# Layered causal retention with MLPs, interleaved with a routed mixture of experts

A Trainium2 kernel in raw Bass, and a series of changes to it. Each change is traced through the code, then its result is given.

The kernel runs L retention layers over B = 8 sequences as a software pipeline: `steps` calls `step(l, t)` on PE, ACT and DVE, the Pool engine calls its own `step(l, t)` directly, and `at` picks which sequence is at lag 0, 1, 2 or 3. Expert tiles of 128 tokens are threaded through the same steps, 13 turns per loop pass at the places EARLY and LATE, after three turns in step(0, 7) at LATE, LATER and LAST. PE writes PSUM, ACT and DVE evacuate it, the Pool engine does part of the row normalisation, the weight switching and the scatters, and the sync engine loads tiles. In the steps `bank[4]` is shared by three users: the transposed token tile read by DVE, the transposed expert activation read by ACT, and one half of the f1 product, read by a GELU on ACT. Counting semaphores such as `pe_f1`, `G_done`, `h_done` and `xtT_done` order all of these, with wait values computed from the step and tile index.

## The inputs

The reference program's inputs, by name, type and shape:

~~~text
L0_attn_x: float32 [8, 512, 128]
L0_attn_Wkqv: float32 [4, 128, 384]
L0_attn_Wm1: float32 [4, 128, 256]
L0_attn_bm1: float32 [4, 256]
L0_attn_Wm2: float32 [4, 128, 128]
L0_attn_bm2: float32 [4, 128]
L0_attn_gn_g: float32 [4, 128]
L0_attn_gn_b: float32 [4, 128]
L0_attn_Wf1: float32 [4, 128, 256]
L0_attn_bf1: float32 [4, 256]
L0_attn_Wf2: float32 [4, 256, 128]
L0_attn_bf2: float32 [4, 128]
L0_attn_ln_g: float32 [4, 128]
L0_attn_ln_b: float32 [4, 128]
L0_ffn_gate_w: float32 [128, 8]
L0_ffn_w1: float32 [8, 128, 512]
L0_ffn_b1: float32 [8, 512]
L0_ffn_w2: float32 [8, 512, 128]
L0_ffn_b2: float32 [8, 128]
~~~

## The kernel

This version passes the check below. Parts that the changes do not touch are left out, as marked.

~~~python
import concourse.bass as bass
from concourse import mybir
from contextlib import ExitStack
def retention_moe_kernel(nc, x, Wkqv, Wm1, bm1, Wm2, bm2, gn_g, gn_b, Wf1, bf1, Wf2, bf2, ln_g, ln_b,
                         gate_w, w1, b1, w2, b2, row_floor, out):
    f32 = mybir.dt.float32
    i32 = mybir.dt.int32
    u32 = mybir.dt.uint32
    ALU = mybir.AluOpType
    ACT = mybir.ActivationFunctionType
    AX = mybir.AxisListType.X
    B, S, D = x.shape
    L = Wkqv.shape[0]
    E, FF = w1.shape[0], w1.shape[2]
    P = 128
    C = S // P
    KF = FF // P
    NT = B * C
    TOK = B * S
    SLOT_TILES = (TOK + E * (P - 1)) // P
    H1 = D + 1
    ROW = D + 2
    EPS = 1e-5
    TILE_LAG = 3
    TURN_TILES = SLOT_TILES // (L - 1)
    TILES = SLOT_TILES + TILE_LAG
    assert D == P and SLOT_TILES % (L - 1) == 0 and KF == C and TURN_TILES == 13
    x_slots = nc.dram_tensor("x_slots", [TILES * P, ROW], f32, kind="Internal").ap()
    y_rows = nc.dram_tensor("y_rows", [TOK + TILES * P, D], f32, kind="Internal").ap()
    ctx = ExitStack()
    with ctx:
        def sb(name, shape, dt=f32):
            return ctx.enter_context(nc.sbuf_tensor(name, shape, dt))
        def sem(name):
            return ctx.enter_context(nc.semaphore(name))
        pair = ctx.enter_context(nc.psum_tensor("pair", [P, 2, 512], f32))
        bank = {k: ctx.enter_context(nc.psum_tensor(f"bank{k}", [P, 512], f32)) for k in range(2, 8)}
# ... lines 38 to 52 left out
        NPAR = 9
# ... lines 54 to 103 left out
        NROWS = 10 * L
# ... lines 105 to 112 left out
        TE = NT * E
# ... lines 114 to 185 left out
        def need(eng, s, v):
            if not isinstance(v, int) or v > 0:
                eng.wait_ge(s, v)
        def alone(eng, s, v):
            eng.wait_ge(s, v)
            if not isinstance(v, int):
                eng.sem_inc(passed, 1)
        def steps(eng, step, turns, width, lag):
            for t in range(width):
                step(0, t)
            with eng.Fori(1, turns) as l:
                for t in range(width):
                    step(l, t)
            for t in range(lag):
                step(turns, t)
        def at(l, t, late, width, count):
            b, l = (t - late) % width, l + (t - late) // width
            if isinstance(l, int) and (l < 0 or l * width + b >= count):
                return None
            return l * width + b, b, l
        LB = L * B
        LAG = 3
        EARLY, LATE, LATER, LAST = range(4)
        TURNS = [[LATE] if t in (0, 3, 5) else [EARLY, LATE] for t in range(B)]
        assert sum(map(len, TURNS)) == TURN_TILES
        def turn(l, t, place):
            if isinstance(l, int) and (l == 0 or l >= L):
                if l == 0 and t == B - 1 and place != EARLY:
                    j = place - LATE
                    return j, TURN_TILES - TILE_LAG + j
                return None
            if place not in TURNS[t]:
                return None
            k = sum(map(len, TURNS[:t])) + TURNS[t].index(place)
            return (l - 1) * TURN_TILES + TILE_LAG + k, k
        def turns_before(l, t, place):
            if isinstance(l, int) and l == 0:
                return max(0, place - LATE) if t == B - 1 else 0
            if isinstance(l, int) and l >= L:
                return TILES
            k = sum(map(len, TURNS[:t])) + sum(p < place for p in TURNS[t])
            return (l - 1) * TURN_TILES + TILE_LAG + k
        def expert(eng, loaded, j, k, behind):
            if behind == TILE_LAG and k >= 2:
                return loaded[k - 2]
            e = eng.value_load(tile_e[0:1, bass.ds(j - behind, 1)], min_val=0, max_val=E - 1)
            if behind == 1:
                loaded[k] = e
            return e
        def first_turns(j):
            return isinstance(j, int) and j < TILE_LAG
        def buffer_of(k):
            return k % 4 if k < 12 else 4
        def used_before(l, k):
            return (l - 1) * (3 if k < 12 else 1) + (k // 4 if k < 12 else 0)
        @block.sync
        def _(sp):
            def load_x(b):
                sp.dma_start(x_sb[:, b * C:(b + 1) * C, :],
                             x[b].rearrange("(c p) d -> p c d", p=P)).then_inc(x_in[b], 16)
# ... lines 246 to 273 left out
            sp.wait_ge(filled_out, 32)
            sp.dma_start(moe_b1[:, :, :], b1.partition_broadcast(P)).then_inc(bias1_in, 16)
            sp.wait_ge(scattered, 16 * NT)
            def load_tile(j, k):
                if not isinstance(j, int):
                    alone(sp, pe_xt, j - TILE_LAG + 1)
                q = buffer_of(k)
                sp.dma_start(xt[q][:, :], x_slots[bass.ds(j * P, P), :]).then_inc(xt_in[q], 16)
            for j in range(TILE_LAG):
                load_tile(j, TURN_TILES - TILE_LAG + j)
# ... lines 284 to 289 left out
            for q in range(5):
                sp.wait_ge(yt_out[q], 16 * (1 + used_before(L, q if q < 4 else 12)))
            sp.wait_ge(pe_h, TILES - 1)
            for b in range(B):
# ... lines 294 to 301 left out
        def _(pool):
# ... lines 303 to 319 left out
            pool.iota(iota_e[:, :], pattern=[[1, E]], base=-E, channel_multiplier=0,
                      allow_small_or_imprecise_dtypes=True).then_inc(ids_made, 1)
            pool.iota(tile_at[:, :], pattern=[[1, TILES]], base=0, channel_multiplier=0,
                      allow_small_or_imprecise_dtypes=True).then_inc(ids_made, 1)
            pool.iota(filled[:, :], pattern=[[P, NT]], base=0, channel_multiplier=0,
                      allow_small_or_imprecise_dtypes=True).then_inc(ids_made, 1)
            def ln_pow(k, b):
                pool.wait_ge(ln_var, k + 1)
                pool.tensor_tensor(ln_rs[:, b % 2, :], ln_ve[:, b % 2, :], half_neg[:, :], ALU.pow)\
                    .then_inc(ln_rstd, 1)
# ... lines 330 to 332 left out
            def set_m(l):
                need(pool, pe_q, (l + 1) * B)
                pool.tensor_copy(m_l[:, :], next_m[:, l, :]).then_inc(m_set, 1)
            def set_w(l):
                need(pool, pe_a, l * B)
                need(pool, th_done, l * B)
                need(pool, gg_done, l * B)
                need(pool, act_done, l * B)
                pool.tensor_copy(par[:, GATE_B:VAL_B + 1], all_par[:, l, GATE_B:VAL_B + 1])
                pool.tensor_copy(w_l[:, :], all_w[:, l, :]).then_inc(w_set, 1)
            def set_w2(l):
                need(pool, pe_w2, l * B)
                need(pool, gn_affine, l * B)
                pool.tensor_copy(w2_l[:, :], all_w2[:, l, :])
                pool.tensor_copy(par[:, W2_B:GN_B + 1], all_par[:, l, W2_B:GN_B + 1]).then_inc(w2_set, 1)
            def set_f1(l):
                need(pool, G_done, l * B * 2)
                pool.tensor_copy(par[:, F_B:F_B + 2], all_par[:, l, F_B:F_B + 2])
                pool.tensor_copy(f1_l[:, :], all_f1[:, l, :]).then_inc(f1_set, 1)
            def set_f2(l):
                need(pool, pe_z, l * B)
                pool.tensor_copy(f2_l[:, :, :], all_f2[:, l, :, :]).then_inc(f2_set, 1)
            def set_ln(l):
                need(pool, hT_done, l * B)
                need(pool, htok_done, l * B)
                pool.tensor_copy(par[:, LN_G:LN_B + 1], all_par[:, l, LN_G:LN_B + 1])
                pool.tensor_copy(lg_l[:, :], all_lg[:, l, :])
                pool.tensor_copy(lb_l[:, :], all_lb[:, l, :]).then_inc(ln_set, 1)
# ... lines 361 to 365 left out
            pool.wait_ge(ln_in, 32)
            def scatter(first, last):
                for k in range(first, last):
                    pool.indirect_dma_start(x_slots[:, :], bass.IndirectOffsetOnAxis(ap=pos[:, k:k + 1], axis=0),
                                            xn[:, k, :], None).then_inc(scattered, 16)
            def step(l, t):
                first = isinstance(l, int) and l == 0
                ends = isinstance(l, int) and l == L
                if not ends and t in (1, 2):
                    (set_w2 if t == 1 else set_f2)(l)
                if w := at(l, t, 3, B, LB):
                    n, b, _ = w
                    if b == 0:
                        pool.wait_ge(ln_set, w[2] + 1)
                    pool.wait_ge(z_done, n + 1)
                    pool.tensor_tensor(hg[:, :, :], zhat[:, b % 2, :, :],
                                       lg_l[:, :].unsqueeze(1).broadcast_to([P, C, D]), ALU.mult)\
                        .then_inc(hg_done, 1)
                    pool.wait_ge(hg_done, n + 1)
                    pool.tensor_tensor(htok[:, b * C:(b + 1) * C, 0:D], hg[:, :, :],
                                       lb_l[:, :].unsqueeze(1).broadcast_to([P, C, D]), ALU.add)\
                        .then_inc(htok_done, 1)
                tile_rows(l, t, EARLY)
                if first and t >= 2:
                    if t == 2:
                        pool.wait_ge(route_done, 1)
                        pool.wait_ge(filled_out, 32)
                    scatter(NT * (t - 2) // (B - 2), NT * (t - 1) // (B - 2))
                if not ends and t in (0, 1, 2, B - 1):
                    {0: set_w, 1: set_f1, 2: set_ln, B - 1: set_m}[t](l)
                tile_rows(l, t, LATE)
                if w := at(l, t, 1, B, LB):
                    pool.wait_ge(gn_var, w[0] + 1)
                    pool.tensor_tensor(gn_rs[:, :], gn_ve[:, :], half_neg[:, 0:1], ALU.pow).then_inc(gn_rstd, 1)
                if w := at(l, t, 2, B, LB):
                    ln_pow(w[0] + B, w[1])
                if w := at(l, t, 1, B, LB):
                    n, b, _ = w
                    pool.wait_ge(gn_done, n + 1)
                    pool.tensor_tensor(y_sb[:, :], gn_sb[:, :], hT[:, b, :], ALU.add).then_inc(y_done, 1)
            def tile_rows(l, t, place):
                w = turn(l, t, place)
                if w is None or first_turns(w[0]):
                    return
                j, k = w
                q = buffer_of(k)
                pool.wait_ge(yt_out[q], 16 * (1 + used_before(l, k)))
                pool.tensor_copy(tile_ids[q][:, :], slot_ids[:, bass.ds(j - TILE_LAG, 1)]).then_inc(ids_set, 1)
                alone(pool, ids_set, j - TILE_LAG + 1)
                alone(pool, yt_done, j - TILE_LAG + 1)
                pool.indirect_dma_start(y_rows[:, :], bass.IndirectOffsetOnAxis(ap=tile_ids[q][:, :], axis=0),
                                        yt[q][:, :], None).then_inc(yt_out[q], 16)
            pool.tensor_copy(m_l[:, :], next_m[:, L - 1, :]).then_inc(m_set, 1)
            for t in range(B):
# ... lines 420 to 424 left out
            for q in range(5):
                pool.indirect_dma_start(y_rows[:, :], bass.IndirectOffsetOnAxis(ap=tile_ids[q][:, :], axis=0),
                                        yt[q][:, :], None).then_inc(yt_out[q], 16)
            pool.wait_ge(ids_in, 16)
            with pool.Fori(1, L) as l:
# ... lines 430 to 439 left out
            for b in range(B):
                pool.wait_ge(e_s, b + 1)
                pool.tensor_tensor(x_sb[:, b * C:(b + 1) * C, :], x_sb[:, b * C:(b + 1) * C, :],
                                   u_sb[:, :, :] if b % 2 else A_sb[:, :, :], ALU.add).then_inc(e_o, 1)
        @block.scalar
        def _(act):
# ... lines 446 to 449 left out
            def ln_apply(k, b, dst, src, done):
                act.wait_ge(ln_shift, k + 1)
                for c in range(C):
                    last = act.activation(dst(c), src(c), ACT.Identity, bias=ln_nb[:, b % 2, c:c + 1],
                                          scale=ln_rs[:, b % 2, c:c + 1])
                last.then_inc(done, 1)
            for b in range(B + 1):
# ... lines 457 to 461 left out
                    ln_apply(b, b, lambda c: xn[:, b * C + c, 0:D], lambda c: x_sb[:, b * C + c, :], xn_done)
                if b:
                    act.wait_ge(pe_xT, b)
                    act.activation(hT[:, b - 1, :], pair[:, (b - 1) % 2, :], ACT.Copy).then_inc(xT_done, 1)
            def tile_in(l, t, place):
                w = turn(l, t, place)
                if w is not None and not (isinstance(w[0], int) and w[0] < 2):
                    act.wait_ge(pe_hT, w[0] - 1)
                    act.activation(h_T[:, :], bank[4][:, :], ACT.Copy).then_inc(hT_copied, 1)
            def tile_gelu(l, t, place):
                w = turn(l, t, place)
                if w is not None and not (isinstance(w[0], int) and w[0] < 1):
                    act.wait_ge(hb_done, w[0])
                    act.activation(h_act[:, :], h_in[:, :], ACT.Gelu).then_inc(h_done, 1)
            def step(l, t):
                if w := at(l, t, 0, B, LB):
                    act.wait_ge(pe_q, w[0] + 1)
                    act.activation(q_sb[:, :], pair[:, 0, :], ACT.Copy).then_inc(q_done, 1)
                    if isinstance(l, int) and l == 0 and t == 0:
                        act.wait_ge(r_shift, 1)
                        act.activation(r_a[:, :, :], r_c[:, :, :], ACT.Exp).then_inc(r_exp, 1)
                if w := at(l, t, 3, B, LB):
                    n, b, _ = w
                    need(act, hg_done, n - 1)
                    ln_apply(n + B, b, lambda c: zhat[:, b % 2, c, :], lambda c: bank[7][:, c * D:(c + 1) * D], z_done)
                if w := at(l, t, 1, B, LB):
                    act.wait_ge(pe_g, w[0] + 1)
                    act.activation(th_sb[:, :], bank[3][:, :], ACT.Tanh, bias=par[:, GATE_B:GATE_B + 1],
                                   scale=0.5).then_inc(th_done, 1)
                    act.activation(gg_sb[:, :], bank[3][:, :], ACT.Identity, bias=par[:, GATE_B:GATE_B + 1],
                                   scale=0.5).then_inc(gg_done, 1)
                tile_in(l, t, EARLY)
                if w := at(l, t, 3, B, LB):
                    n, b, _ = w
                    act.wait_ge(pe_zT, n + 1)
                    if b == 0:
                        act.wait_ge(ln_set, w[2] + 1)
                    act.activation(hT[:, b, :], pair[:, 1, :], ACT.Identity, bias=par[:, LN_B:LN_B + 1],
                                   scale=par[:, LN_G:LN_G + 1]).then_inc(hT_done, 1)
                tile_gelu(l, t, EARLY)
                if w := at(l, t, 2, B, LB):
                    for k in range(2):
                        act.wait_ge(pe_f1, w[0] * 2 + k + 1)
                        act.activation(G_sb[:, k, :], bank[4 - k][:, :], ACT.Gelu,
                                       bias=par[:, F_B + k:F_B + k + 1]).then_inc(G_done, 1)
                for place in (LATE, LATER, LAST):
                    tile_in(l, t, place)
                    if place == LATE and (w := at(l, t, 0, B, LB)):
                        act.wait_ge(pe_uT, w[0] + 1)
                        act.activation(uT_sb[:, :], bank[2][:, :], ACT.Copy).then_inc(uT_done, 1)
                    if place == LATE and (w := at(l, t, 1, B, LB)):
                        act.wait_ge(gn_affine, w[0] + 1)
                        act.activation(gn_sb[:, :], bank[6][:, :], ACT.Identity, bias=gn_bi[:, :],
                                       scale=gn_sc[:, :]).then_inc(gn_done, 1)
                    tile_gelu(l, t, place)
            steps(act, step, L, B, LAG)
            for b in range(B):
                act.wait_ge(y_in[b], 16)
                need(act, e_s, b - 1)
                if b == 0:
                    act.wait_ge(e_half, 1)
                for c in range(C):
                    k = b * C + c
                    last = act.activation((th_sb if b % 2 else gg_sb)[:, c * D:(c + 1) * D],
                                          y_tok[:, b, c * D:(c + 1) * D], ACT.Tanh, scale=half_w[:, k:k + 1])
                last.then_inc(e_th, 1)
        @block.vector
        def _(dve):
            loaded = {}
            def ln_stats(k, b, src):
                for c in range(C):
                    last = dve.bn_stats(ln_st[:, b % 2, c, :], src(c))
                last.then_inc(ln_chain, 1)
                alone(dve, ln_chain, 2 * k + 1)
                for c in range(C):
                    last = dve.bn_aggr(ln_mv[:, b % 2, c, :], ln_st[:, b % 2, c, :])
                last.then_inc(ln_chain, 1)
                dve.wait_ge(ln_chain, 2 * k + 2)
                dve.tensor_scalar(ln_ve[:, b % 2, :], ln_mv[:, b % 2, :, 1], EPS, None, ALU.add)\
                    .then_inc(ln_var, 1)
            def ln_shifts(k, b):
                dve.wait_ge(ln_rstd, k + 1)
                dve.scalar_tensor_tensor(ln_nb[:, b % 2, :], ln_mv[:, b % 2, :, 0], -1.0, ln_rs[:, b % 2, :],
                                         ALU.mult, ALU.mult).then_inc(ln_shift, 1)
            bm1T = rowsT[:, R_BM1:R_BM1 + 2 * L].rearrange("p (l k) -> p l k", k=2)
            bf1T = rowsT[:, R_BF1:R_BF1 + 2 * L].rearrange("p (l k) -> p l k", k=2)
            def products(l):
                dve.wait_ge(pe_prod, l + 1)
                src = bank[4 + l % 2]
                dve.tensor_copy(next_m[:, (l - 1) % L, :], src[:, 0:D])
                dve.tensor_copy(all_w[:, l, :], src[:, D:3 * D])
                dve.tensor_tensor(all_par[:, l, F_B:F_B + 2], bf1T[:, l, :], src[:, 3 * D:3 * D + 2],
                                  ALU.subtract).then_inc(prod_done, 1)
# ... lines 555 to 576 left out
            def chain(inst):
                inst.then_inc(r_step, 1)
                done[0] += 1
                dve.wait_ge(r_step, done[0])
            def over_e(v):
                return v.unsqueeze(2).broadcast_to([P, NT, E])
            def over_t(v):
                return v.unsqueeze(1).broadcast_to([P, NT, E])
            def choose():
# ... lines 586 to 597 left out
                chain(dve.reciprocal(weight[:, :], r_sum[:, :]))
                dve.tensor_scalar(half_w[:, :], weight[:, :], 0.5, None, ALU.mult).then_inc(e_half, 1)
            def place():
                dve.wait_ge(pe_prefix, 1)
                prefix = bank[5][:, 0:TE].rearrange("p (t e) -> p t e", e=E)
# ... lines 603 to 609 left out
                chain(dve.tensor_tensor(r_k[:, :, :], r_n[:, :].unsqueeze(2).broadcast_to([P, E, NT]),
                                        filled[:, :].unsqueeze(1).broadcast_to([P, E, NT]), ALU.is_gt))
                chain(dve.tensor_reduce(r_nt[:, :], r_k[:, :, :], AX, ALU.add))
                chain(dve.tensor_tensor_scan(r_end[:, :], ones[:, 0:E], r_nt[:, :], 0.0, ALU.mult, ALU.add))
                chain(dve.tensor_tensor(r_base[:, :], r_end[:, :], r_nt[:, :], ALU.subtract))
                chain(dve.scalar_tensor_tensor(r_base[:, :], r_base[:, :], float(P), r_prev[:, :], ALU.mult, ALU.subtract))
                chain(dve.tensor_tensor(r_lg[:, :, :], r_cum[:, :, :].rearrange("p e t -> p t e"), total, ALU.subtract))
                chain(dve.tensor_tensor(r_lg[:, :, :], r_lg[:, :, :], prefix, ALU.add))
                chain(dve.tensor_tensor(r_lg[:, :, :], r_lg[:, :, :], over_t(r_base[:, :]), ALU.add))
                chain(dve.tensor_tensor(r_lg[:, :, :], r_lg[:, :, :], r_oh[:, :, :], ALU.mult))
                chain(dve.tensor_reduce(posf[:, :], r_lg[:, :, :], AX, ALU.add))
                chain(dve.tensor_copy(pos[:, :], posf[:, :]))
                chain(dve.tensor_tensor(r_te[:, :, :], tile_at[:, :].unsqueeze(2).broadcast_to([P, TILES, E]),
                                        r_end[:, :].unsqueeze(1).broadcast_to([P, TILES, E]), ALU.is_ge))
                chain(dve.tensor_reduce(tile_ef[:, :], r_te[:, :, :], AX, ALU.add))
                dve.tensor_scalar(tile_e[:, :], tile_ef[:, :], float(E - 1), None, ALU.min).then_inc(route_done, 1)
            u_pair = pair[:, :, 0:2 * H1].rearrange("p k (c w) -> p k c w", c=2)
            def step(l, t):
                if w := at(l, t, 0, B, LB):
                    n, b, _ = w
                    dve.wait_ge(pe_S, n + 1)
                    dve.tensor_copy(S_sb[:, 0, :], pair[:, 1, 0:H1]).then_inc(S_part, 1)
                    for c in range(1, C - 1):
                        dve.wait_ge(S_part, n * (C - 2) + c)
                        dve.tensor_tensor(S_sb[:, c, :], pair[:, 1, c * H1:(c + 1) * H1], S_sb[:, c - 1, :], ALU.add)\
                            .then_inc(S_part if c < C - 2 else S_done, 1)
                tile_out(l, t, EARLY)
                if w := at(l, t, 0, B, LB):
                    n, b, _ = w
                    dve.wait_ge(pe_A, n + 1)
                    dve.tensor_tensor(A_sb[:, :, :], pair[:, 0, :].rearrange("p (c i) -> p c i", c=C),
                                      causal[:, :].unsqueeze(1).broadcast_to([P, C, P]), ALU.mult)\
                        .then_inc(A_done, 1)
                if w := at(l, t, 1, B, LB):
                    n, b, _ = w
                    dve.wait_ge(gg_done, n + 1)
                    dve.wait_ge(th_done, n + 1)
                    dve.scalar_tensor_tensor(gate_t[:, :], th_sb[:, :], 1.0, gg_sb[:, :], ALU.add, ALU.mult)\
                        .then_inc(gt_done, 1)
                    dve.wait_ge(gt_done, n + 1)
                    dve.wait_ge(pe_a, n + 1)
                    dve.scalar_tensor_tensor(act_sb[:, :], bank[2][:, :], par[:, VAL_B:VAL_B + 1], gate_t[:, :],
                                             ALU.add, ALU.mult).then_inc(act_done, 1)
                tile_hidden(l, t, EARLY)
                if w := at(l, t, 0, B, LB):
                    n, b, _ = w
# ... lines 656 to 668 left out
                if w := at(l, t, 1, B, LB):
# ... lines 670 to 674 left out
                    alone(dve, gs_chain, n * 3 + 1)
                    dve.bn_aggr(gs_mv[:, :], gs_st[:, :]).then_inc(gs_chain, 1)
                    dve.wait_ge(gs_chain, n * 3 + 2)
                    dve.tensor_tensor(gs[:, 0:1], gs_mv[:, 0:1], par[:, W2_B:W2_B + 1], ALU.add).then_inc(gs_chain, 1)
                    dve.wait_ge(gs_chain, n * 3 + 3)
                    dve.scalar_tensor_tensor(gs[:, 1:2], gs[:, 0:1], gs[:, 0:1], gs_mv[:, 1:2], ALU.mult, ALU.add)\
                        .then_inc(gs_done, 1)
                for place_ in (LATE, LATER, LAST):
                    tile_out(l, t, place_)
                    if place_ == LATE and (w := at(l, t, 1, B, LB)):
                        n, b, _ = w
                        dve.wait_ge(pe_gn, n + 1)
                        dve.tensor_copy(gn_m[:, :], bank[3][:, 0:2]).then_inc(gn_chain, 1)
                        dve.wait_ge(gn_chain, n * 4 + 1)
                        dve.scalar_tensor_tensor(gn_nv[:, :], gn_m[:, 0:1], gn_m[:, 0:1], gn_m[:, 1:2],
                                                 ALU.mult, ALU.subtract).then_inc(gn_chain, 1)
                        dve.wait_ge(gn_chain, n * 4 + 2)
                        dve.tensor_scalar(gn_ve[:, :], gn_nv[:, :], -1.0, EPS, ALU.mult, ALU.add).then_inc(gn_var, 1)
                    if place_ == LATE and (w := at(l, t, 2, B, LB)):
                        dve.wait_ge(pe_z, w[0] + 1)
                        ln_stats(w[0] + B, w[1], lambda c: bank[7][:, c * D:(c + 1) * D])
                    if place_ == LATE and (w := at(l, t, 1, B, LB)):
                        n, b, _ = w
                        dve.wait_ge(gn_rstd, n + 1)
# ... lines 699 to 702 left out
                        dve.scalar_tensor_tensor(gn_bi[:, :], gn_d[:, :], gn_sc[:, :], par[:, GN_B:GN_B + 1],
                                                 ALU.mult, ALU.add).then_inc(gn_affine, 1)
                    tile_hidden(l, t, place_)
                    if place_ == LATE and (w := at(l, t, 2, B, LB)):
                        ln_shifts(w[0] + B, w[1])
                if isinstance(l, int) and l == 0 and t < 2:
                    (choose, place)[t]()
            def tile_out(l, t, place_):
                w = turn(l, t, place_)
                if w is None or first_turns(w[0]):
                    return
                j, k = w
                q = buffer_of(k)
                e = expert(dve, loaded, j, k, TILE_LAG)
                bias = moe_b2[:, bass.ds(e, 1), :].rearrange("p a f -> p (a f)")
                dve.wait_ge(yt_out[q], 16 * (1 + used_before(l, k)))
                dve.wait_ge(pe_y, j - TILE_LAG + 1)
                dve.tensor_tensor(yt[q][:, :], bank[5][:, 0:D], bias, ALU.add).then_inc(yt_done, 1)
            def tile_hidden(l, t, place_):
                w = turn(l, t, place_)
                if w is None:
                    return
                j, k = w
                if not (isinstance(j, int) and j < 1):
                    e = expert(dve, loaded, j, k, 1)
                    bias = moe_b1[:, bass.ds(e, 1), :].rearrange("p a f -> p (a f)")
                    if isinstance(j, int) and j == 1:
                        dve.wait_ge(experts_in, 48)
                        dve.wait_ge(bias1_in, 16)
                    need(dve, h_done, j - 1)
                    dve.wait_ge(pe_h, j)
                    dve.tensor_tensor(h_in[:, :], bank[5][:, :], bias, ALU.add).then_inc(hb_done, 1)
                dve.wait_ge(pe_xt, j + 1)
                dve.tensor_copy(xtT[:, :], bank[4][:, 0:P]).then_inc(xtT_done, 1)
            steps(dve, step, L, B, LAG)
            for b in range(B):
                dve.wait_ge(e_th, b + 1)
                f = (th_sb if b % 2 else gg_sb)
                dve.scalar_tensor_tensor(f[:, :], f[:, :], 1.0, y_tok[:, b, :], ALU.add, ALU.mult).then_inc(e_t, 1)
                dve.wait_ge(e_t, b + 1)
                dve.wait_ge(e_sw, b + 1)
                need(dve, e_o, b - 1)
                dve.tensor_tensor((u_sb if b % 2 else A_sb)[:, :, :], f[:, :].rearrange("p (c d) -> p c d", c=C),
                                  sw[:, b * C:(b + 1) * C, 0:D], ALU.mult).then_inc(e_s, 1)
        @block.tensor
        def _(pe):
            mm = nc.tensor.matmul
            loaded = {}
            pe.wait_ge(const_made, 6)
            pe.wait_ge(rows_in, 16 * 8)
            pe.transpose(bank[6][:, 0:NROWS], rows[:, :], ident[0:NROWS, 0:NROWS]).then_inc(pe_rows, 1)
            def weights_T(l):
                need(pe, wT_done, l - 1)
                for j, part in enumerate((1, 0, 2)):
                    last = pe.transpose(bank[2 + l % 2][:, j * D:(j + 1) * D],
                                        wkqv_sb[:, l, part * D:(part + 1) * D], ident[:, :])
                last.then_inc(pe_wT, 1)
            def products(l):
                pe.wait_ge(wT_done, l + 1)
                need(pe, prod_done, l - 1)
                dst, src = bank[4 + l % 2], wT_sb[l % 2]
                mm(dst[:, 0:D], src[:, 0:D], src[:, D:2 * D], start=True, stop=True)
                mm(dst[:, D:3 * D], src[:, 2 * D:3 * D], wm1_sb[:, l, :], start=True, stop=True)
                for k in range(2):
                    last = mm(dst[:, 3 * D + k:3 * D + k + 1], all_f1[:, l, k * D:(k + 1) * D],
                              rowsT[:, R_BF2 + l:R_BF2 + l + 1], start=True, stop=True)
                last.then_inc(pe_prod, 1)
# ... lines 770 to 796 left out
            pe.wait_ge(prod_done, L)
            def tile_back(l, t, place, gelu_read):
                w = turn(l, t, place)
                if w is None:
                    return
                j, k = w
                if not first_turns(j):
                    e = expert(pe, loaded, j, k, TILE_LAG)
                    of_e = [moe_w2[:, bass.ds(e, 1), i, :].rearrange("p a d -> p (a d)") for i in range(KF)]
                    pe.wait_ge(hT_copied, j - 2)
                    pe.wait_ge(hb_done, j - 1)
                    for i in range(KF):
                        last = mm(bank[5][:, 0:D], h_T[:, i * P:(i + 1) * P], of_e[i],
                                  start=i == 0, stop=i == KF - 1)
                    last.then_inc(pe_y, 1)
                if not (isinstance(j, int) and j < 2):
                    pe.wait_ge(h_done, j - 1)
                    pe.wait_ge(xtT_done, j)
                    pe.wait_ge(G_done, gelu_read)
                    for i in range(KF):
                        last = pe.transpose(bank[4][:, i * P:(i + 1) * P], h_act[:, i * P:(i + 1) * P], ident[:, :])
                    last.then_inc(pe_hT, 1)
            def tile_front(l, t, place, gelu_read):
                w = turn(l, t, place)
                if w is None:
                    return
                j, k = w
                if not (isinstance(j, int) and j < 1):
                    e = expert(pe, loaded, j, k, 1)
                    of_e = moe_w1[:, bass.ds(e, 1), :].rearrange("p a f -> p (a f)")
                    if isinstance(j, int) and j == 1:
                        pe.wait_ge(experts_in, 48)
                    pe.wait_ge(xtT_done, j)
                    if isinstance(j, int):
                        need(pe, hb_done, j - 1)
                    need(pe, yt_done, j - 2)
                    mm(bank[5][:, :], xtT[:, :], of_e,
                       start=True, stop=True).then_inc(pe_h, 1)
                q = buffer_of(k)
                before_l = used_before(l, k) + (1 if q >= 2 else 0) if not isinstance(l, int) else 0
                pe.wait_ge(xt_in[q], 16 * (before_l + 1))
                need(pe, hT_copied, j - 1)
                pe.wait_ge(G_done, gelu_read)
                pe.transpose(bank[4][:, 0:P], xt[q][:, 0:D], ident[:, :]).then_inc(pe_xt, 1)
            def step(l, t):
                first = isinstance(l, int) and l == 0
                if w := at(l, t, 0, B, LB):
                    n, b, _ = w
                    tok = (lambda c: xn[:, b * C + c, 0:H1]) if first else (lambda c: htok[:, b * C + c, :])
                    if not first:
                        pe.wait_ge(htok_done, n - B + 1)
                        pe.wait_ge(hT_done, n - B + 1)
                    need(pe, u_done, n)
                    for c in range(C - 1):
                        last = mm(pair[:, 1, c * H1:(c + 1) * H1], tok(c)[:, 0:D], tok(c), start=True, stop=True)
                    last.then_inc(pe_S, 1)
                    if b == 0:
                        pe.wait_ge(m_set, w[2] + 1)
                    mm(pair[:, 0, :], m_l[:, :], hT[:, b, :], start=True, stop=True).then_inc(pe_q, 1)
                if w := at(l, t, 1, B, LB):
                    n, b, _ = w
                    pe.wait_ge(uT_done, n + 1)
                    if b == 0:
                        pe.wait_ge(w_set, w[2] + 1)
                    need(pe, gn_chain, 4 * n - 3)
                    mm(bank[3][:, :], w_l[:, D:2 * D], uT_sb[:, :], start=True, stop=True).then_inc(pe_g, 1)
                    mm(bank[2][:, :], w_l[:, 0:D], uT_sb[:, :], start=True, stop=True).then_inc(pe_a, 1)
                n2 = l * B + t - 2
                tile_back(l, t, EARLY, n2 * 2 - 1)
                if w := at(l, t, 0, B, LB):
                    n, b, _ = w
                    pe.wait_ge(q_done, n + 1)
                    for c in range(C):
                        at_c = slice(c * P, (c + 1) * P)
                        last = mm(pair[:, 0, at_c], hT[:, b, at_c], q_sb[:, at_c], start=True, stop=True)
                    last.then_inc(pe_A, 1)
                tile_front(l, t, EARLY, n2 * 2 - 1)
                if w := at(l, t, 3, B, LB):
                    n, b, _ = w
                    pe.wait_ge(z_done, n + 1)
                    need(pe, S_done, n + LAG + 1 if not (isinstance(n, int) and n + LAG >= LB) else LB)
                    need(pe, u_done, n + LAG if not (isinstance(n, int) and n + LAG >= LB) else LB)
                    for c in range(C):
                        last = pe.transpose(pair[:, 1, c * P:(c + 1) * P], zhat[:, b % 2, c, :], ident[:, :])
                    last.then_inc(pe_zT, 1)
                if w := at(l, t, 2, B, LB):
                    n, b, _ = w
                    pe.wait_ge(y_done, n + 1)
                    if b == 0:
                        pe.wait_ge(f1_set, w[2] + 1)
                    need(pe, xtT_done, turns_before(l, t, LATE))
                    need(pe, G_done, 2 * n - 1)
                    need(pe, gg_done, n + 2 if not (isinstance(n, int) and n + 2 > LB) else LB)
                    for k in range(2):
                        mm(bank[4 - k][:, :], f1_l[:, k * D:(k + 1) * D], y_sb[:, :], start=True, stop=True)\
                            .then_inc(pe_f1, 1)
                if w := at(l, t, 0, B, LB):
                    n, b, _ = w
                    tok = (lambda c: xn[:, b * C + c, 0:H1]) if first else (lambda c: htok[:, b * C + c, :])
                    pe.wait_ge(A_done, n + 1)
                    pe.wait_ge(S_done, n + 1)
                    need(pe, hT_done, n - LAG + 1)
                    for c in range(C):
                        dst = pair[:, c // 2, (c % 2) * H1:(c % 2 + 1) * H1]
                        last = mm(dst, A_sb[:, c, :], tok(c), start=True, stop=c == 0)
                        if c:
                            last = mm(dst, q_sb[:, c * P:(c + 1) * P], S_sb[:, c - 1, :], start=False, stop=True)
                    last.then_inc(pe_u, 1)
                if w := at(l, t, 1, B, LB):
                    n, b, _ = w
                    pe.wait_ge(act_done, n + 1)
                    if b == 0:
                        pe.wait_ge(w2_set, w[2] + 1)
                    need(pe, gn_done, n)
                    mm(bank[6][:, :], w2_l[:, :], act_sb[:, :], start=True, stop=True).then_inc(pe_w2, 1)
                tile_back(l, t, LATE, n2 * 2 + 1)
                if w := at(l, t, 2, B, LB):
                    n, b, _ = w
                    need(pe, z_done, n)
                    pe.wait_ge(G_done, 2 * n + 2)
                    if b == 0:
                        pe.wait_ge(f2_set, w[2] + 1)
                    for c in range(C):
                        at_c = slice(c * P, (c + 1) * P)
                        mm(bank[7][:, at_c], y_sb[:, at_c], ident[:, :], start=True, stop=False, is_transpose=True)
                        for k in range(2):
                            last = mm(bank[7][:, at_c], G_sb[:, k, at_c], f2_l[:, k, :], start=False, stop=k == 1)
                    last.then_inc(pe_z, 1)
                if w := at(l, t, 1, B, LB):
                    n, b, _ = w
                    pe.wait_ge(gs_done, n + 1)
                    need(pe, G_done, 2 * n)
                    pe.wait_ge(gg_done, n + 1)
                    mm(bank[3][:, 0:2], mean_of[:, :], gs[:, :], start=True, stop=True).then_inc(pe_gn, 1)
                tile_front(l, t, LATE, n2 * 2 + 1)
                if w := at(l, t, 0, B, LB):
                    n, b, _ = w
                    pe.wait_ge(u_done, n + 1)
                    need(pe, act_done, n)
                    for c in range(C):
                        last = pe.transpose(bank[2][:, c * P:(c + 1) * P], u_sb[:, c, :], ident[:, :])
                    last.then_inc(pe_uT, 1)
                for place in (LATER, LAST):
                    tile_back(l, t, place, n2 * 2 + 1)
                    tile_front(l, t, place, n2 * 2 + 1)
                if isinstance(l, int) and l == 0 and t == 0:
                    pe.wait_ge(r_shift, 2)
                    oh = r_oh[:, :, :].rearrange("p t e -> p (t e)")
                    mm(bank[5][:, 0:TE], before[:, :], oh, start=True, stop=True)
                    mm(bank[5][:, TE:2 * TE], ones[:, 0:P], oh, start=True, stop=True).then_inc(pe_prefix, 1)
                if isinstance(l, int) and l == 0 and t == B - 2:
                    pe.wait_ge(route_done, 1)
            steps(pe, step, L, B, LAG)
_INS = ['L0_attn_x', 'L0_attn_Wkqv', 'L0_attn_Wm1', 'L0_attn_bm1', 'L0_attn_Wm2', 'L0_attn_bm2', 'L0_attn_gn_g',
        'L0_attn_gn_b', 'L0_attn_Wf1', 'L0_attn_bf1', 'L0_attn_Wf2', 'L0_attn_bf2', 'L0_attn_ln_g', 'L0_attn_ln_b',
        'L0_ffn_gate_w', 'L0_ffn_w1', 'L0_ffn_b1', 'L0_ffn_w2', 'L0_ffn_b2']
def kernel(**inputs):
# ... lines 954 to 959 left out
    for name in _INS:
        a = np.ascontiguousarray(inputs[name])
        arrays[f"in_{name}"] = a
        args.append(nc.dram_tensor(f"in_{name}", a.shape, mb.dt.from_np(a.dtype), kind="ExternalInput").ap())
    B, S, D = inputs['L0_attn_x'].shape
    i = np.arange(S, dtype=np.float32).reshape(S // 128, 128).T
    arrays["row_floor"] = np.ascontiguousarray(np.sqrt(np.float32(D)) * (1 + np.sqrt(i))).astype(np.float32)
    args.append(nc.dram_tensor("row_floor", arrays["row_floor"].shape, mb.dt.float32, kind="ExternalInput").ap())
    out = nc.dram_tensor("out", (B, S, D), mb.dt.float32, kind="ExternalOutput").ap()
# ... lines 969 to 972 left out
~~~

## The check

Each version is built for the chip and then run in the instruction-level simulator with its race detector on. The run must end, and the outputs must be finite and agree with the reference within bounds. A version can fail by a data race (a PSUM bank conflict among them), a semaphore race, a deadlock, NaN or inf, wrong values, a read of memory that it has not written, or a refusal by the build. The simulator fills memory that was never written with NaN and refuses most reads of bytes that still belong to an earlier tile.

## Change 1, to the kernel above

~~~diff
--- before.py
+++ after.py
@@ -468,18 +468,23 @@
                 if w is not None and not (isinstance(w[0], int) and w[0] < 2):
                     act.wait_ge(pe_hT, w[0] - 1)
                     act.activation(h_T[:, :], bank[4][:, :], ACT.Copy).then_inc(hT_copied, 1)
-            def tile_gelu(l, t, place):
-                w = turn(l, t, place)
+            def tile_gelu(w):
                 if w is not None and not (isinstance(w[0], int) and w[0] < 1):
                     act.wait_ge(hb_done, w[0])
                     act.activation(h_act[:, :], h_in[:, :], ACT.Gelu).then_inc(h_done, 1)
+            def last_turn(l, t):
+                if isinstance(l, int) and (l == 0 or t > 0):
+                    return None
+                return turn(l, t - 1, LATE) if t else ((l - 1) * TURN_TILES + TILE_LAG - 1, TURN_TILES - 1)
             def step(l, t):
+                first = isinstance(l, int) and l == 0
                 if w := at(l, t, 0, B, LB):
                     act.wait_ge(pe_q, w[0] + 1)
                     act.activation(q_sb[:, :], pair[:, 0, :], ACT.Copy).then_inc(q_done, 1)
                     if isinstance(l, int) and l == 0 and t == 0:
                         act.wait_ge(r_shift, 1)
                         act.activation(r_a[:, :, :], r_c[:, :, :], ACT.Exp).then_inc(r_exp, 1)
+                tile_gelu(last_turn(l, t))
                 if w := at(l, t, 3, B, LB):
                     n, b, _ = w
                     need(act, hg_done, n - 1)
@@ -498,11 +503,11 @@
                         act.wait_ge(ln_set, w[2] + 1)
                     act.activation(hT[:, b, :], pair[:, 1, :], ACT.Identity, bias=par[:, LN_B:LN_B + 1],
                                    scale=par[:, LN_G:LN_G + 1]).then_inc(hT_done, 1)
-                tile_gelu(l, t, EARLY)
+                tile_gelu(turn(l, t, EARLY))
                 if w := at(l, t, 2, B, LB):
                     for k in range(2):
                         act.wait_ge(pe_f1, w[0] * 2 + k + 1)
-                        act.activation(G_sb[:, k, :], bank[4 - k][:, :], ACT.Gelu,
+                        act.activation(G_sb[:, k, :], bank[3 + k][:, :], ACT.Gelu,
                                        bias=par[:, F_B + k:F_B + k + 1]).then_inc(G_done, 1)
                 for place in (LATE, LATER, LAST):
                     tile_in(l, t, place)
@@ -513,7 +518,8 @@
                         act.wait_ge(gn_affine, w[0] + 1)
                         act.activation(gn_sb[:, :], bank[6][:, :], ACT.Identity, bias=gn_bi[:, :],
                                        scale=gn_sc[:, :]).then_inc(gn_done, 1)
-                    tile_gelu(l, t, place)
+                    if first and place < LAST:
+                        tile_gelu(turn(l, t, place))
             steps(act, step, L, B, LAG)
             for b in range(B):
                 act.wait_ge(y_in[b], 16)
@@ -634,6 +640,7 @@
                         dve.tensor_tensor(S_sb[:, c, :], pair[:, 1, c * H1:(c + 1) * H1], S_sb[:, c - 1, :], ALU.add)\
                             .then_inc(S_part if c < C - 2 else S_done, 1)
                 tile_out(l, t, EARLY)
+                tile_expert(l, t, EARLY)
                 if w := at(l, t, 0, B, LB):
                     n, b, _ = w
                     dve.wait_ge(pe_A, n + 1)
@@ -681,6 +688,7 @@
                         .then_inc(gs_done, 1)
                 for place_ in (LATE, LATER, LAST):
                     tile_out(l, t, place_)
+                    tile_expert(l, t, place_)
                     if place_ == LATE and (w := at(l, t, 1, B, LB)):
                         n, b, _ = w
                         dve.wait_ge(pe_gn, n + 1)
@@ -718,22 +726,25 @@
                 dve.wait_ge(yt_out[q], 16 * (1 + used_before(l, k)))
                 dve.wait_ge(pe_y, j - TILE_LAG + 1)
                 dve.tensor_tensor(yt[q][:, :], bank[5][:, 0:D], bias, ALU.add).then_inc(yt_done, 1)
+            def tile_expert(l, t, place_):
+                w = turn(l, t, place_)
+                if w is not None and not (isinstance(w[0], int) and w[0] < 1):
+                    expert(dve, loaded, w[0], w[1], 1)
             def tile_hidden(l, t, place_):
                 w = turn(l, t, place_)
                 if w is None:
                     return
                 j, k = w
+                dve.wait_ge(pe_xt, j + 1)
+                dve.tensor_copy(xtT[:, :], bank[4][:, 0:P]).then_inc(xtT_done, 1)
                 if not (isinstance(j, int) and j < 1):
-                    e = expert(dve, loaded, j, k, 1)
-                    bias = moe_b1[:, bass.ds(e, 1), :].rearrange("p a f -> p (a f)")
                     if isinstance(j, int) and j == 1:
                         dve.wait_ge(experts_in, 48)
                         dve.wait_ge(bias1_in, 16)
                     need(dve, h_done, j - 1)
                     dve.wait_ge(pe_h, j)
-                    dve.tensor_tensor(h_in[:, :], bank[5][:, :], bias, ALU.add).then_inc(hb_done, 1)
-                dve.wait_ge(pe_xt, j + 1)
-                dve.tensor_copy(xtT[:, :], bank[4][:, 0:P]).then_inc(xtT_done, 1)
+                    dve.tensor_tensor(h_in[:, :], bank[5][:, :], moe_b1[:, bass.ds(loaded[k], 1), :]
+                                      .rearrange("p a f -> p (a f)"), ALU.add).then_inc(hb_done, 1)
             steps(dve, step, L, B, LAG)
             for b in range(B):
                 dve.wait_ge(e_th, b + 1)
@@ -884,11 +895,12 @@
                     pe.wait_ge(y_done, n + 1)
                     if b == 0:
                         pe.wait_ge(f1_set, w[2] + 1)
-                    need(pe, xtT_done, turns_before(l, t, LATE))
-                    need(pe, G_done, 2 * n - 1)
                     need(pe, gg_done, n + 2 if not (isinstance(n, int) and n + 2 > LB) else LB)
+                    need(pe, G_done, 2 * n)
                     for k in range(2):
-                        mm(bank[4 - k][:, :], f1_l[:, k * D:(k + 1) * D], y_sb[:, :], start=True, stop=True)\
+                        if k == 1:
+                            need(pe, xtT_done, turns_before(l, t, LATE))
+                        mm(bank[3 + k][:, :], f1_l[:, k * D:(k + 1) * D], y_sb[:, :], start=True, stop=True)\
                             .then_inc(pe_f1, 1)
                 if w := at(l, t, 0, B, LB):
                     n, b, _ = w
~~~

The change swaps the banks of the two f1 halves in PE and ACT, defers each step's last tile GELU to the following step, and makes `tile_hidden` copy `xtT` before the bias add. Two things are to be checked: whether `last_turn` yields every tile's GELU once and in order, and whether each `gelu_read` count ensures that ACT has finished reading `bank[4]` before PE overwrites it.

In the loop, `tile_gelu(last_turn(l, t))` takes the LATE tile of step t - 1 and `tile_gelu(turn(l, t, EARLY))` the next one, where the step has an EARLY turn; every loop step has a LATE turn. At l = 1, t = 0 the deferred tile is 2, which `first and place < LAST` left over after tile 1. At l = L it is TILES - 1. Tiles 1 to TILES - 1 come once, in order.

ACT's k = 1 GELU now reads `bank[4]` and raises `G_done` to 2n + 2. At l = 1, t = 0, n2 = 6, and the LATE `tile_back` (j = 3) waits for `n2 * 2 + 1` = 13, which the k = 0 read of `bank[3]` supplies.

Its `h_done` 2 and `hT_copied` 1 come from ACT work placed before both GELUs. `pe.wait_ge(G_done, 2 * n + 2)`, 14, stands only in the later z block; it covers the `bank[4]` transposes of the other calls, not those of the LATE `tile_back`. PE's transpose of `h_act` can write `bank[4]` during the k = 1 read, a collision under the Trainium skill's page "PSUM — Partial Sum Buffer".

Verdict: it fails with a data race.

Result: the version failed with a data race.

~~~text
PsumBankConflict: PSUM bank conflict (core 0): PE WRITE(bank4) and the earlier Activation READ(bank4) both use PSUM bank 4, partitions 0-31, and nothing orders them: the earlier instruction is Activation instruction #140 and engine PE is only synchronized with Activation instructions through #139. Two engines may not access one 2048-byte PSUM bank within the same 32-partition quadrant at the same time, reads included and whether or not their bytes overlap (here partitions 0-127 on Activation and 0-127 on PE): the bank is one single-ported RAM per partition and the hardware does not arbitrate. On trn2 the NEFF runs to completion and NRT reports TRAINIUM_NC_ERROR_TYPE_PSUM_COLLISION (NRT_EXEC_COMPLETED_WITH_ERR, code 1004), a colliding read can return corrupted data and a colliding Activation or DVE write is mostly dropped; measured for every pairing of a PE write, an Activation read or write and a DVE read or write in one block, clean across quadrants and across banks. Order the two with a semaphore wait, or put them on different banks. (neuron-cc's scheduler fences such pairs, in a pass concourse does not run; Tile serializes the accesses to each PSUM bank.)
[cut]
~~~

## Change 2, to the kernel above

~~~diff
--- before.py
+++ after.py
@@ -862,7 +862,7 @@
                     mm(bank[3][:, :], w_l[:, D:2 * D], uT_sb[:, :], start=True, stop=True).then_inc(pe_g, 1)
                     mm(bank[2][:, :], w_l[:, 0:D], uT_sb[:, :], start=True, stop=True).then_inc(pe_a, 1)
                 n2 = l * B + t - 2
-                tile_back(l, t, EARLY, n2 * 2 - 1)
+                tile_back(l, t, EARLY, n2 * 2)
                 if w := at(l, t, 0, B, LB):
                     n, b, _ = w
                     pe.wait_ge(q_done, n + 1)
@@ -870,7 +870,7 @@
                         at_c = slice(c * P, (c + 1) * P)
                         last = mm(pair[:, 0, at_c], hT[:, b, at_c], q_sb[:, at_c], start=True, stop=True)
                     last.then_inc(pe_A, 1)
-                tile_front(l, t, EARLY, n2 * 2 - 1)
+                tile_front(l, t, EARLY, n2 * 2)
                 if w := at(l, t, 3, B, LB):
                     n, b, _ = w
                     pe.wait_ge(z_done, n + 1)
~~~

The change raises by one the `G_done` count that the EARLY calls of `tile_back` and `tile_front` wait for before writing `bank[4]`. Two things are to be checked: whether ACT can reach `G_done` of `n2 * 2` without needing anything PE issues after these waits, and whether that count covers the last GELU read of `bank[4]` before either EARLY transpose writes it.

ACT raises `G_done` twice per sequence: to 2n + 1 after the k = 0 GELU reads `bank[4]`, and to 2n + 2 after k = 1 reads `bank[3]`. EARLY turns occur in the loop at t = 1, 2, 4, 6 and 7, so step t - 1 lies in the same pass and its lag-2 sequence is n = n2 - 1. PE's z block there already executed `pe.wait_ge(G_done, 2 * n + 2)`. At l = 1, t = 1, n2 = 7, and that wait and the raised one both ask for 14. The two GELUs needed `pe_f1` 13 and 14, from matmuls of the earlier step. The raised waits are met on arrival and need nothing issued later.

The last GELU read of `bank[4]` before these transposes is k = 0 of sequence n2 - 1, count 13, and 14 includes it. The f1 matmul that refills `bank[4]` for n2 follows both EARLY calls in PE's step. The other readers keep their own waits: `xtT_done` for DVE's copy, `hT_copied` for ACT's. Every write to `bank[4]` stays ordered.

Verdict: it passes the check.

Result: the version passed the check.

## Change 3, to the kernel above

~~~diff
--- before.py
+++ after.py
@@ -928,7 +928,7 @@
                     need(pe, G_done, 2 * n)
                     pe.wait_ge(gg_done, n + 1)
                     mm(bank[3][:, 0:2], mean_of[:, :], gs[:, :], start=True, stop=True).then_inc(pe_gn, 1)
-                tile_front(l, t, LATE, n2 * 2 + 1)
+                tile_front(l, t, LATE, n2 * 2 + 2)
                 if w := at(l, t, 0, B, LB):
                     n, b, _ = w
                     pe.wait_ge(u_done, n + 1)
@@ -937,8 +937,8 @@
                         last = pe.transpose(bank[2][:, c * P:(c + 1) * P], u_sb[:, c, :], ident[:, :])
                     last.then_inc(pe_uT, 1)
                 for place in (LATER, LAST):
-                    tile_back(l, t, place, n2 * 2 + 1)
-                    tile_front(l, t, place, n2 * 2 + 1)
+                    tile_back(l, t, place, n2 * 2 + 2)
+                    tile_front(l, t, place, n2 * 2 + 2)
                 if isinstance(l, int) and l == 0 and t == 0:
                     pe.wait_ge(r_shift, 2)
                     oh = r_oh[:, :, :].rearrange("p t e -> p (t e)")
~~~

The change raises by one the `G_done` count awaited by the LATE `tile_front` and by the LATER and LAST calls of `tile_back` and `tile_front`. Two things are to be checked: whether the LATE `tile_back`, left at `n2 * 2 + 1`, writes `bank[4]` only after its GELU read, and whether ACT can reach `n2 * 2 + 2` without work that PE issues after the raised waits.

PE's f1 loop and ACT's GELU both use `bank[4 - k]`, so k = 0 is `bank[4]` and k = 1 is `bank[3]`. ACT's GELU read of `bank[4]` raises `G_done` to 2n + 1. The LATE `tile_back` waits for `n2 * 2 + 1`; at l = 1, t = 0, n2 = 6 and the value is 13, exactly that read. Of the two GELU reads only k = 1 may still run, and it is on another bank. `xtT_done` at j covers DVE's copy of the previous tile. In step(0, 7) the LATE turn has j = 0, for which `tile_back` writes nothing.

The raised waits all stand after PE's z block, which holds `pe.wait_ge(G_done, 2 * n + 2)` for n = n2 in the same step. Both ask for 14 at l = 1, t = 0, and for 12 in step(0, 7), where n2 = 5. ACT's second GELU needs `pe_f1` at 2n2 + 2, from a matmul issued before the LATE `tile_back`. `G_done` only grows, so PE passes the raised waits at once, and no cycle arises.

Verdict: it passes the check.

Result: the version passed the check.

## Change 4, to the kernel above

~~~diff
--- before.py
+++ after.py
@@ -884,11 +884,12 @@
                     pe.wait_ge(y_done, n + 1)
                     if b == 0:
                         pe.wait_ge(f1_set, w[2] + 1)
-                    need(pe, xtT_done, turns_before(l, t, LATE))
-                    need(pe, G_done, 2 * n - 1)
                     need(pe, gg_done, n + 2 if not (isinstance(n, int) and n + 2 > LB) else LB)
+                    need(pe, G_done, 2 * n)
                     for k in range(2):
-                        mm(bank[4 - k][:, :], f1_l[:, k * D:(k + 1) * D], y_sb[:, :], start=True, stop=True)\
+                        if k == 1:
+                            need(pe, xtT_done, turns_before(l, t, LATE))
+                        mm(bank[3 + k][:, :], f1_l[:, k * D:(k + 1) * D], y_sb[:, :], start=True, stop=True)\
                             .then_inc(pe_f1, 1)
                 if w := at(l, t, 0, B, LB):
                     n, b, _ = w
@@ -909,7 +910,7 @@
                         pe.wait_ge(w2_set, w[2] + 1)
                     need(pe, gn_done, n)
                     mm(bank[6][:, :], w2_l[:, :], act_sb[:, :], start=True, stop=True).then_inc(pe_w2, 1)
-                tile_back(l, t, LATE, n2 * 2 + 1)
+                tile_back(l, t, LATE, n2 * 2 + 2)
                 if w := at(l, t, 2, B, LB):
                     n, b, _ = w
                     need(pe, z_done, n)
~~~

The change makes PE write the first f1 half to `bank[3]` and the second to `bank[4]`, rearranges the waits before them, and raises the LATE `tile_back` count of `G_done` by one. Two things are to be checked: whether each ACT GELU into `G_sb` reads the bank holding its half when `pe_f1` releases it, and whether ACT can reach the raised count while PE waits.

ACT still reads `bank[4 - k]`: its k = 0 GELU takes `bank[4]` once `pe_f1` reaches 2n + 1. PE's first increment now comes from `bank[3 + k]` with k = 0, which is `bank[3]`. The first f1 pair is in step(0, 2), n = 0. There `pe_f1` = 1 says that `bank[3]` is filled; the matmul into `bank[4]` supplies count 2.

The printed earlier writer of `bank[4]` is PE's `products` for even l, which fills columns 0 to 3 * D + 1 = 385. Tile turns start in step(0, 7). The GELU reads all 512 columns, so 386 to 511 can still be unwritten when count 1 releases it. The read is also unordered against the k = 1 write; nothing makes the read wait until that matmul delivers the unwritten columns, so it can meet them unwritten.

The raised LATE count closes no circle: at l = 1, t = 0 it is 14, and the GELU that supplies it needs `pe_f1` 14, from a matmul already issued. The fault is the read in step(0, 2).

Verdict: it reads memory that it has not written, or goes out of bounds.

Result: the version read memory that it had not written, or went out of bounds.

~~~text
RuntimeError: Attempt to read data for psum tensor bank4 (id: 4) accessed memory that's partially uninitialized
~~~

## Change 5, on top of change 3

~~~diff
--- before.py
+++ after.py
@@ -468,18 +468,23 @@
                 if w is not None and not (isinstance(w[0], int) and w[0] < 2):
                     act.wait_ge(pe_hT, w[0] - 1)
                     act.activation(h_T[:, :], bank[4][:, :], ACT.Copy).then_inc(hT_copied, 1)
-            def tile_gelu(l, t, place):
-                w = turn(l, t, place)
+            def tile_gelu(w):
                 if w is not None and not (isinstance(w[0], int) and w[0] < 1):
                     act.wait_ge(hb_done, w[0])
                     act.activation(h_act[:, :], h_in[:, :], ACT.Gelu).then_inc(h_done, 1)
+            def last_turn(l, t):
+                if isinstance(l, int) and (l == 0 or t > 0):
+                    return None
+                return turn(l, t - 1, LATE) if t else ((l - 1) * TURN_TILES + TILE_LAG - 1, TURN_TILES - 1)
             def step(l, t):
+                first = isinstance(l, int) and l == 0
                 if w := at(l, t, 0, B, LB):
                     act.wait_ge(pe_q, w[0] + 1)
                     act.activation(q_sb[:, :], pair[:, 0, :], ACT.Copy).then_inc(q_done, 1)
                     if isinstance(l, int) and l == 0 and t == 0:
                         act.wait_ge(r_shift, 1)
                         act.activation(r_a[:, :, :], r_c[:, :, :], ACT.Exp).then_inc(r_exp, 1)
+                tile_gelu(last_turn(l, t))
                 if w := at(l, t, 3, B, LB):
                     n, b, _ = w
                     need(act, hg_done, n - 1)
@@ -498,11 +503,11 @@
                         act.wait_ge(ln_set, w[2] + 1)
                     act.activation(hT[:, b, :], pair[:, 1, :], ACT.Identity, bias=par[:, LN_B:LN_B + 1],
                                    scale=par[:, LN_G:LN_G + 1]).then_inc(hT_done, 1)
-                tile_gelu(l, t, EARLY)
+                tile_gelu(turn(l, t, EARLY))
                 if w := at(l, t, 2, B, LB):
                     for k in range(2):
                         act.wait_ge(pe_f1, w[0] * 2 + k + 1)
-                        act.activation(G_sb[:, k, :], bank[4 - k][:, :], ACT.Gelu,
+                        act.activation(G_sb[:, k, :], bank[3 + k][:, :], ACT.Gelu,
                                        bias=par[:, F_B + k:F_B + k + 1]).then_inc(G_done, 1)
                 for place in (LATE, LATER, LAST):
                     tile_in(l, t, place)
@@ -513,7 +518,8 @@
                         act.wait_ge(gn_affine, w[0] + 1)
                         act.activation(gn_sb[:, :], bank[6][:, :], ACT.Identity, bias=gn_bi[:, :],
                                        scale=gn_sc[:, :]).then_inc(gn_done, 1)
-                    tile_gelu(l, t, place)
+                    if first and place < LAST:
+                        tile_gelu(turn(l, t, place))
             steps(act, step, L, B, LAG)
             for b in range(B):
                 act.wait_ge(y_in[b], 16)
@@ -634,6 +640,7 @@
                         dve.tensor_tensor(S_sb[:, c, :], pair[:, 1, c * H1:(c + 1) * H1], S_sb[:, c - 1, :], ALU.add)\
                             .then_inc(S_part if c < C - 2 else S_done, 1)
                 tile_out(l, t, EARLY)
+                tile_expert(l, t, EARLY)
                 if w := at(l, t, 0, B, LB):
                     n, b, _ = w
                     dve.wait_ge(pe_A, n + 1)
@@ -681,6 +688,7 @@
                         .then_inc(gs_done, 1)
                 for place_ in (LATE, LATER, LAST):
                     tile_out(l, t, place_)
+                    tile_expert(l, t, place_)
                     if place_ == LATE and (w := at(l, t, 1, B, LB)):
                         n, b, _ = w
                         dve.wait_ge(pe_gn, n + 1)
@@ -718,22 +726,25 @@
                 dve.wait_ge(yt_out[q], 16 * (1 + used_before(l, k)))
                 dve.wait_ge(pe_y, j - TILE_LAG + 1)
                 dve.tensor_tensor(yt[q][:, :], bank[5][:, 0:D], bias, ALU.add).then_inc(yt_done, 1)
+            def tile_expert(l, t, place_):
+                w = turn(l, t, place_)
+                if w is not None and not (isinstance(w[0], int) and w[0] < 1):
+                    expert(dve, loaded, w[0], w[1], 1)
             def tile_hidden(l, t, place_):
                 w = turn(l, t, place_)
                 if w is None:
                     return
                 j, k = w
+                dve.wait_ge(pe_xt, j + 1)
+                dve.tensor_copy(xtT[:, :], bank[4][:, 0:P]).then_inc(xtT_done, 1)
                 if not (isinstance(j, int) and j < 1):
-                    e = expert(dve, loaded, j, k, 1)
-                    bias = moe_b1[:, bass.ds(e, 1), :].rearrange("p a f -> p (a f)")
                     if isinstance(j, int) and j == 1:
                         dve.wait_ge(experts_in, 48)
                         dve.wait_ge(bias1_in, 16)
                     need(dve, h_done, j - 1)
                     dve.wait_ge(pe_h, j)
-                    dve.tensor_tensor(h_in[:, :], bank[5][:, :], bias, ALU.add).then_inc(hb_done, 1)
-                dve.wait_ge(pe_xt, j + 1)
-                dve.tensor_copy(xtT[:, :], bank[4][:, 0:P]).then_inc(xtT_done, 1)
+                    dve.tensor_tensor(h_in[:, :], bank[5][:, :], moe_b1[:, bass.ds(loaded[k], 1), :]
+                                      .rearrange("p a f -> p (a f)"), ALU.add).then_inc(hb_done, 1)
             steps(dve, step, L, B, LAG)
             for b in range(B):
                 dve.wait_ge(e_th, b + 1)
@@ -862,7 +873,7 @@
                     mm(bank[3][:, :], w_l[:, D:2 * D], uT_sb[:, :], start=True, stop=True).then_inc(pe_g, 1)
                     mm(bank[2][:, :], w_l[:, 0:D], uT_sb[:, :], start=True, stop=True).then_inc(pe_a, 1)
                 n2 = l * B + t - 2
-                tile_back(l, t, EARLY, n2 * 2 - 1)
+                tile_back(l, t, EARLY, n2 * 2)
                 if w := at(l, t, 0, B, LB):
                     n, b, _ = w
                     pe.wait_ge(q_done, n + 1)
@@ -870,7 +881,7 @@
                         at_c = slice(c * P, (c + 1) * P)
                         last = mm(pair[:, 0, at_c], hT[:, b, at_c], q_sb[:, at_c], start=True, stop=True)
                     last.then_inc(pe_A, 1)
-                tile_front(l, t, EARLY, n2 * 2 - 1)
+                tile_front(l, t, EARLY, n2 * 2)
                 if w := at(l, t, 3, B, LB):
                     n, b, _ = w
                     pe.wait_ge(z_done, n + 1)
~~~

The change makes ACT read the f1 halves from `bank[3 + k]`, defers each step's last tile GELU, copies `xtT` before the bias add, and raises the EARLY `G_done` counts by one. Two things are to be checked: whether the deferred GELUs raise `h_done` once per tile without a cycle of waits, and whether PE's f1 matmul for each `k` writes the bank ACT reads after `pe_f1`.

In step(0, 7) ACT does tile 1 at LATER. Loop step t then does the LATE tile of t - 1 and the EARLY tile of t, if there is one; at t = 0 the deferred index is `(l - 1) * TURN_TILES + TILE_LAG - 1`, and step(L, 0) does TILES - 1. Each of tiles 1 to TILES - 1 raises `h_done` once. Tile j needs `hb_done` j; `tile_hidden` and `tile_back` of turn j need `h_done` j - 1. Within its step a deferred GELU follows at most the `q_sb` copy, whose `pe_q` comes from the first block of PE's step, so no cycle forms.

PE's f1 loop still writes `bank[4 - k]`: k = 0 to `bank[4]`, k = 1 to `bank[3]`. In step(0, 2), n = 0, ACT's k = 0 GELU waits for `pe_f1` 1 and reads `bank[3]`. That count belongs to the `bank[4]` matmul; PE issues the `bank[3]` matmul with no wait between. Read and write can overlap in one bank, a collision under the Trainium skill's page "PSUM — Partial Sum Buffer".

The LATE `tile_back` wait of `n2 * 2 + 1` also misses the k = 1 read of `bank[4]`, but it first transposes at l = 1, later.

Verdict: it fails with a data race.

Result: the version failed with a data race.

~~~text
PsumBankConflict: PSUM bank conflict (core 0): Activation READ(bank3) and the earlier PE WRITE(bank3) both use PSUM bank 3, partitions 0-31, and nothing orders them: the earlier instruction is PE instruction #149 and engine Activation is only synchronized with PE instructions through #148. Two engines may not access one 2048-byte PSUM bank within the same 32-partition quadrant at the same time, reads included and whether or not their bytes overlap (here partitions 0-127 on PE and 0-127 on Activation): the bank is one single-ported RAM per partition and the hardware does not arbitrate. On trn2 the NEFF runs to completion and NRT reports TRAINIUM_NC_ERROR_TYPE_PSUM_COLLISION (NRT_EXEC_COMPLETED_WITH_ERR, code 1004), a colliding read can return corrupted data and a colliding Activation or DVE write is mostly dropped; measured for every pairing of a PE write, an Activation read or write and a DVE read or write in one block, clean across quadrants and across banks. Order the two with a semaphore wait, or put them on different banks. (neuron-cc's scheduler fences such pairs, in a pass concourse does not run; Tile serializes the accesses to each PSUM bank.)
[cut]
~~~
